# A change to a kernel

A Trainium2 kernel in raw Bass. Each change is traced through the code before it is run; then its result is given, and at the end why.

## The inputs

From the reference program:

~~~python
kernel_name = 'mk_conv_seq_d2_conv_nchw512_3c52a3'
~~~

The reference program's inputs, by name, type and shape:

~~~text
x: float32 [8, 512, 32, 32]
L0_conv_gn_scale: float32 [512]
L0_conv_gn_bias: float32 [512]
L0_conv_qkv_w: float32 [1536, 512]
L0_conv_qkv_b: float32 [1536]
L0_conv_proj_w: float32 [512, 512]
L0_conv_proj_b: float32 [512]
L1_conv_Wq: float32 [64, 512]
L1_conv_bq: float32 [64]
L1_conv_Wk: float32 [64, 512]
L1_conv_bk: float32 [64]
L1_conv_Wv: float32 [512, 512]
L1_conv_bv: float32 [512]
L1_conv_gamma: float32 [1]
~~~

## The kernel

This version passes the check below. Parts that the changes do not touch are left out, as marked.

~~~python
from contextlib import ExitStack
import concourse.bass as bass
from concourse import mybir
F32 = mybir.dt.float32
F32R = mybir.dt.float32r
I32 = mybir.dt.int32
ALU = mybir.AluOpType
ACT = mybir.ActivationFunctionType
AX_X = mybir.AxisListType.X
P = 128
B, C, N = 8, 512, 1024
KC = C // P
BANK = 512
HALVES = N // BANK
HEADS, HD = 8, 64
PAIRS = HEADS // 2
QT = N // P
KT = N // P
UNIT = 4
UQ = UNIT * P // 2
GROUP = 16
DQK = 64
EPS = 1e-5
S_BANK, T_BANK, O_BANK = 0, 4, 6
QK_ITEMS = 2 * PAIRS * HALVES
V_ITEMS = N // P
PJ_ITEMS = KC * HALVES
STEPS = HEADS * QT
UNITS = STEPS // UNIT
def layer0(nc, x, w_qkv, w_proj, gn_scale, gn_bias, b_qk, b_v, b_proj, eye, x1_dram):
    q_dram = [nc.dram_tensor(f"q_{p}_scratch", (C, N), F32, kind="Internal").ap() for p in ("hi", "lo")]
    k_dram = [nc.dram_tensor(f"k_{p}_scratch", (C, N), F32, kind="Internal").ap() for p in ("hi", "lo")]
    v_dram = nc.dram_tensor("v_scratch", (HEADS, N, HD), F32, kind="Internal").ap()
    with ExitStack() as ctx:
        def sb(name, shape, dt=F32):
            return ctx.enter_context(nc.sbuf_tensor(name, shape, dt))
        def sem(name):
            return ctx.enter_context(nc.semaphore(name))
        ps = ctx.enter_context(nc.psum_tensor("ps0", [P, 8, BANK], F32))
        wq = [sb(f"wqkv_{p}", [P, KC, 3 * C], F32R) for p in ("hi", "lo")]
        wp = [sb(f"wproj_{p}", [P, KC, C], F32R) for p in ("hi", "lo")]
        ho = [sb(f"ho_{p}", [P, KC, N], F32R) for p in ("hi", "lo")]
        q_st = sb("q_st", [P, 2, N], F32R)
        k_hh = sb("k_hh", [P, 2, N], F32R)
        k_ll = sb("k_ll", [P, 2, N], F32R)
# ... lines 46 to 48 left out
        qk_stage = [sb(f"qk_stage_{p}", [P, 2, BANK], F32R) for p in ("hi", "lo")]
        v_stage = sb("v_stage", [P, 2, BANK])
        xb = sb("xb", [P, KC, N])
# ... lines 52 to 55 left out
        bv_row = sb("bv_row", [P, C])
# ... lines 57 to 65 left out
        gn = sb("gn", [P, 64])
        bqk_sb, scale_sb, bias_sb, bproj_sb = par[:, 0:8], par[:, 8:12], par[:, 12:16], par[:, 16:20]
        consts_in = sem("consts_in")
        w_in = [sem(f"w_in_{i}") for i in range(4)]
        x_in = sem("x_in")
        w_hi_done = sem("w_hi_done")
        w_lo_done = sem("w_lo_done")
        setup_done = sem("setup_done")
        gn_chain = sem("gn_chain")
        gn_done = sem("gn_done")
        h_hi_done = sem("h_hi_done")
        h_lo_done = sem("h_lo_done")
        qkv_ready = sem("qkv_ready")
        qk_hi_done = sem("qk_hi_done")
        qk_lo_done = sem("qk_lo_done")
        v_done = sem("v_done")
        qk_stored = [sem(f"qk_stored_{i}") for i in range(2)]
        v_stored = [sem(f"v_stored_{i}") for i in range(2)]
        qk_loaded = [sem(f"qk_loaded_{i}") for i in range(2)]
# ... lines 85 to 96 left out
        o_done = sem("o_done")
        o_moved = [sem(f"o_moved_{i}") for i in range(2)]
        xr_in = sem("xr_in")
        pj_most = sem("pj_most")
        pj_ready = sem("pj_ready")
        pj_done = sem("pj_done")
        x1_stored = sem("x1_stored")
# ... lines 104 to 106 left out
        res = pt[:, 0, :, :].rearrange("p k n -> p (k n)").rearrange("p (j n) -> p j n", n=BANK)
        def x_tiles(b):
            return x[b].rearrange("(k p) n -> p k n", p=P)
        def starts(b, pair):
            return b * STEPS + pair * 2 * QT, b * UNITS + pair * 4
        def over_pairs(eng, b, body):
            body(*starts(b, 0), None, 0, True, False)
            with eng.Fori(0, PAIRS - 2) as middle:
                body(*starts(b, middle + 1), b * UNITS + middle * 4 + 2, middle + 1, False, False)
            body(*starts(b, PAIRS - 1), b * UNITS + (PAIRS - 2) * 4 + 2, PAIRS - 1, False, True)
        with nc.Block() as block:
            @block.sync
            def _(sp):
                sp.dma_start(xb[:], x_tiles(0)).then_inc(x_in, 16)
                sp.dma_start(ident[:], eye).then_inc(consts_in, 16)
                sp.dma_start(bqk_sb, b_qk).then_inc(consts_in, 16)
                sp.dma_start(scale_sb, gn_scale).then_inc(consts_in, 16)
                sp.dma_start(bias_sb, gn_bias).then_inc(consts_in, 16)
                sp.dma_start(bproj_sb, b_proj).then_inc(consts_in, 16)
                sp.dma_start(bv_row[:], b_v.broadcast_to([P, C])).then_inc(consts_in, 16)
                for block_of in range(4):
                    src = w_proj if block_of == 3 else w_qkv[:, block_of * C:(block_of + 1) * C]
                    sp.dma_start(w_raw[block_of], src.rearrange("(k p) o -> p k o", p=P)).then_inc(w_in[block_of], 16)
                def load_stacks(rows, e):
                    lo, hi = slice(0, HD), slice(HD, P)
                    for dst, src in ((q_st[lo, e, :], q_dram[0]), (q_st[hi, e, :], q_dram[1]),
                                     (k_hh[lo, e, :], k_dram[0]), (k_hh[hi, e, :], k_dram[0]),
                                     (k_ll[lo, e, :], k_dram[1]), (k_ll[hi, e, :], k_dram[1])):
                        sp.dma_start(dst.bitcast(F32), src[rows, :]).then_inc(qk_loaded[e], 16)
                def load_v(head, e):
                    sp.dma_start(v_sb[:, e, :, :], v_dram[head].rearrange("(t p) d -> p t d", p=P)).then_inc(v_loaded[e], 16)
                with sp.Fori(0, B) as b:
                    for i in range(QK_ITEMS):
                        tile, half = i // 2, i % 2
                        pair, dst = tile // 2, (q_dram, k_dram)[tile % 2]
                        sp.wait_ge(qk_lo_done, b * QK_ITEMS + i + 1)
                        for part in range(2):
                            sp.dma_start(dst[part][pair * P:(pair + 1) * P, half * BANK:(half + 1) * BANK],
                                         qk_stage[part][:, i % 2, :].bitcast(F32)).then_inc(qk_stored[i % 2], 16)
                        if i == 5:
                            for slot in range(2):
                                sp.wait_ge(qk_stored[slot], b * 16 * QK_ITEMS + 64)
                            for e in range(2):
                                load_stacks(slice(e * HD, (e + 1) * HD), e)
                    sp.wait_ge(h_lo_done, b * KC + KC)
                    sp.dma_start(xb[:], x_tiles((b + 1) % B)).then_inc(x_in, 16)
                    for i in range(V_ITEMS):
                        sp.wait_ge(v_done, b * V_ITEMS + i + 1)
                        sp.dma_start(v_dram[:, i * P:(i + 1) * P, :].rearrange("h p d -> p h d"),
                                     v_stage[:, i % 2, :].rearrange("p (h d) -> p h d", h=HEADS)).then_inc(v_stored[i % 2], 16)
                    v_count = sp.to_reg(b * 8 * V_ITEMS + 8 * V_ITEMS)
                    qk_count = sp.to_reg(b * 16 * QK_ITEMS + 16 * QK_ITEMS)
                    for slot in range(2):
                        sp.wait_ge(v_stored[slot], v_count)
                        sp.wait_ge(qk_stored[slot], qk_count)
                    for e in range(2):
                        load_v(e, e)
                    with sp.Fori(0, PAIRS - 1) as pair:
                        for e in range(2):
                            head = pair * 2 + 2 + e
                            rows = bass.ds(head * HD, HD)
                            scores_of = sp.to_reg(b * STEPS + pair * 2 * QT + (e + 1) * QT)
                            values_of = sp.to_reg(b * UNITS + pair * 4 + (e + 1) * 2)
                            sp.wait_ge(s_ready, scores_of)
                            load_stacks(rows, e)
                            sp.wait_ge(pv_ready, values_of)
                            load_v(head, e)
                    tiles = x_tiles(b)
                    sp.wait_ge(pv_ready, b * UNITS + UNITS - 1)
                    sp.dma_start(res.rearrange("p j n -> p (j n)").rearrange("p (k n) -> p k n", k=KC), tiles).then_inc(xr_in, 16)
            @block.gpsimd
            def _(pool):
                def move_unit(u, slot, head_pair, e, half):
                    if slot is not None:
                        pool.wait_ge(o_done, u + 1)
                    for part in range(2):
                        for c in range(2):
                            dst = ho[part][e * HD:(e + 1) * HD, bass.ds(head_pair, 1),
                                           half * BANK + c * UQ:half * BANK + (c + 1) * UQ]
                            src = o_stage[c * HD:(c + 1) * HD, slot, part:part + 1, :]
                            pool.dma_start(dst.bitcast(F32), src.bitcast(F32)).then_inc(o_moved[slot], 16)
                with pool.Fori(0, B) as b:
                    with pool.Fori(0, PAIRS) as pair:
                        for k in range(4):
                            move_unit(b * UNITS + pair * 4 + k, k % 2, pair, k // 2, k % 2)
                    for j in range(PJ_ITEMS):
                        o, half = j // 2, j % 2
                        pool.wait_ge(pj_done, b * PJ_ITEMS + j + 1)
                        pool.dma_start(x1_dram[b, o * P:(o + 1) * P, half * BANK:(half + 1) * BANK],
                                       res[:, j, :]).then_inc(x1_stored, 16)
                pool.wait_ge(x1_stored, B * PJ_ITEMS * 16)
            @block.scalar
            def _(act):
                def weights_hi(i):
                    act.wait_ge(w_in[i], 16)
                    nc.scalar.activation(w_parts[0][i], w_raw[i], ACT.Copy, scale=HD ** -0.5 if i == 0 else 1.0
                                         ).then_inc(w_hi_done, 1)
                def exp(s, t, u_par):
                    act.wait_ge(max_done, s + 1)
                    nc.scalar.activation(pr[:, t % 2, :],
                                         ps[:, S_BANK + 2 * (t % 2):S_BANK + 2 * (t % 2) + 2, :].rearrange("p a n -> p (a n)"),
                                         ACT.Exp, bias=neg_max[:, t % 4:t % 4 + 1], scale=1.0,
                                         accum_out=row_sum[:, u_par, t % UNIT:t % UNIT + 1]).then_inc(exp_done, 1)
                def bc_copy(u, par):
                    act.wait_ge(pv_ready, u + 1)
                    nc.scalar.activation(r_bc[:, par, :], ps[:, O_BANK + par, UQ:2 * UQ], ACT.Copy).then_inc(bc_done, 1)
                def pair_steps(s0, u0, back, pair, first, last):
                    for i in range(2 * QT):
                        act.wait_ge(t_ready, 2 * s0 + 2 * i + 1)
                        nc.scalar.activation(pt[:, (i // UNIT) % 2, 0:4, (i % UNIT) * P:(i % UNIT + 1) * P],
                                             ps[:, T_BANK, :].rearrange("p (k q) -> p k q", k=4), ACT.Copy).then_inc(t_act, 1)
                        if i % UNIT == UNIT - 1 and not (first and i < UNIT):
                            bc_copy(u0 + i // UNIT - 1, (i // UNIT - 1) % 2)
                        if not (last and i == 2 * QT - 1):
                            exp(s0 + i + 1, (i + 1) % QT, ((i + 1) // UNIT) % 2)
                def split_hi(b, k):
                    act.wait_ge(gn_done, b * KC + k + 1)
                    nc.scalar.activation(ho[0][:, k, :], xb[:, k, :], ACT.Identity, bias=bias_sb[:, k:k + 1],
                                         scale=1.0).then_inc(h_hi_done, 1)
                weights_hi(0)
                weights_hi(1)
                for k in range(KC):
                    split_hi(0, k)
                weights_hi(2)
                weights_hi(3)
                with act.Fori(0, B) as b:
                    for i in range(QK_ITEMS):
                        tile = i // 2
                        col = (tile % 2) * 4 + tile // 2
                        act.wait_ge(qkv_ready, b * (QK_ITEMS + V_ITEMS) + i + 1)
                        if i >= 2:
                            act.wait_ge(qk_stored[i % 2], b * 16 * QK_ITEMS + (i // 2) * 32)
                        nc.scalar.activation(qk_stage[0][:, i % 2, :], ps[:, S_BANK + i % 4, :], ACT.Identity,
                                             bias=bqk_sb[:, col:col + 1], scale=1.0).then_inc(qk_hi_done, 1)
                    exp(b * STEPS, 0, 0)
                    over_pairs(act, b, pair_steps)
                    bc_copy(b * UNITS + UNITS - 1, 1)
                    act.wait_ge(pj_most, b + 1)
                    for k in range(KC - 1):
                        split_hi(b + 1, k)
                    act.wait_ge(pj_ready, b * PJ_ITEMS + PJ_ITEMS)
                    split_hi(b + 1, KC - 1)
            @block.vector
            def _(dve):
                def weights_lo(i):
                    dve.wait_ge(w_hi_done, i + 1)
                    if i == 0:
                        last = nc.vector.scalar_tensor_tensor(w_parts[1][i], w_raw[i], HD ** -0.5, w_parts[0][i].bitcast(F32),
                                                              ALU.mult, ALU.subtract)
                    else:
                        last = nc.vector.tensor_tensor(w_parts[1][i], w_raw[i], w_parts[0][i].bitcast(F32), ALU.subtract)
                    last.then_inc(w_lo_done, 1)
                NEWTON = 4
                GN_LINKS = 16 + 3 * NEWTON
                sv = st[:].rearrange("p (s c) -> p s c", s=2)
                means = stt[:, 0:32].rearrange("p (g c) -> p g c", c=GROUP)
                sq3 = sq[:].rearrange("p (g c) -> p g c", c=GROUP)
                group_mean = gs[:, 2:4].unsqueeze(2).broadcast_to([P, 2, GROUP])
                var, root, tmp = gs[:, 4:6], gs[:, 6:8], gs[:, 8:10]
                def norm_stats(b, k, half):
                    if k == 0 and half == 0:
                        dve.wait_ge(x_in, b * 16 + 16)
                    last = nc.vector.bn_stats(bn6[:, k, half, :], xb[:, k, half * BANK:(half + 1) * BANK])
                    if k == KC - 1 and half == 1:
                        last.then_inc(gn_chain, 1)
                def norm_chain(b, part):
                    done = [(0, 6, 10, 12 + 3 * (NEWTON - 2), 12 + 3 * NEWTON)[part]]
                    def wait():
                        done[0] += 1
                        dve.wait_ge(gn_chain, b * GN_LINKS + done[0])
# ... lines 277 to 302 left out
                    if part in (2, 3):
# ... lines 304 to 309 left out
                        for _ in range(2 if part == 3 else NEWTON - 2):
                            wait()
                            nc.vector.tensor_tensor(tmp, root, root, ALU.mult).then_inc(gn_chain, 1)
                            wait()
                            nc.vector.tensor_tensor(tmp, tmp, var, ALU.mult).then_inc(gn_chain, 1)
                            wait()
                            nc.vector.scalar_tensor_tensor(root, tmp, 1.5, root, ALU.add, ALU.mult).then_inc(gn_chain, 1)
                    if part == 4:
                        wait()
                        nc.vector.tensor_copy(means, group_mean)
                        nc.vector.tensor_copy(stt[:, 32:64].rearrange("p (g c) -> p g c", c=GROUP),
                                              root.unsqueeze(2).broadcast_to([P, 2, GROUP])).then_inc(gn_chain, 1)
                        wait()
                        nc.vector.transpose(gn[:], stt[:]).then_inc(gn_chain, 1)
                        wait()
                        nc.vector.tensor_tensor(gn[:, 32:32 + KC], gn[:, 32:32 + KC], scale_sb, ALU.mult).then_inc(gn_chain, 1)
                        wait()
                def norm_apply(k):
                    nc.vector.tensor_scalar(xb[:, k, :], xb[:, k, :], gn[:, k:k + 1], gn[:, 32 + k:33 + k],
                                            ALU.subtract, ALU.mult).then_inc(gn_done, 1)
                def row_max(s, t):
                    dve.wait_ge(s_ready, s + 1)
                    nc.vector.tensor_reduce(neg_max[:, t % 4:t % 4 + 1],
                                            ps[:, S_BANK + 2 * (t % 2):S_BANK + 2 * (t % 2) + 2, :].rearrange("p a n -> p (a n)"),
                                            AX_X, ALU.max, negate=True).then_inc(max_done, 1)
                def inverse_sums(s, u, par):
# ... lines 336 to 339 left out
                    nc.vector.tensor_copy(r_rep[:].rearrange("p j (c d) -> p j c d", c=2),
                                          rv.unsqueeze(3).broadcast_to([P, 2, 2, HD])).then_inc(rep_done, 1)
                def unit_out(u, par, wait_stage, k_stage):
                    dve.wait_ge(bc_done, u + 1)
# ... lines 344 to 351 left out
                def pair_steps(s0, u0, back, pair, first, last):
                    for i in range(2 * QT):
# ... lines 354 to 363 left out
                                unit_out(u0 + k - 1, (k - 1) % 2, not (first and k <= 2),
                                         (u0 + former if first else back + 2 + former) * 32)
                        if last:
                            if i < 2 * KC:
                                norm_stats(b_next, i // 2, i % 2)
                            elif i < 2 * KC + 5:
                                norm_chain(b_next, i - 2 * KC)
                            elif i < 2 * QT - 1:
                                norm_apply(i - 2 * KC - 5)
                            else:
                                norm_apply(2)
                                norm_apply(3)
                def split_lo(b, k):
                    dve.wait_ge(h_hi_done, b * KC + k + 1)
                    nc.vector.scalar_tensor_tensor(ho[1][:, k, :], xb[:, k, :], bias_sb[:, k:k + 1], ho[0][:, k, :].bitcast(F32),
                                                   ALU.add, ALU.subtract).then_inc(h_lo_done, 1)
                def project_out(b, j):
                    dve.wait_ge(pj_ready, b * PJ_ITEMS + j + 1)
                    nc.vector.scalar_tensor_tensor(res[:, j, :], ps[:, j, :], bproj_sb[:, j // 2:j // 2 + 1], res[:, j, :],
                                                   ALU.add, ALU.add).then_inc(pj_done, 1)
                dve.wait_ge(consts_in, 96)
                nc.vector.tensor_scalar(par[:, 0:4], par[:, 0:4], HD ** -0.5, None, ALU.mult).then_inc(setup_done, 1)
                for k in range(KC):
                    for half in range(HALVES):
                        norm_stats(0, k, half)
                for part in range(5):
                    norm_chain(0, part)
                for k in range(KC):
                    norm_apply(k)
                dve.wait_ge(setup_done, 1)
                weights_lo(0)
                weights_lo(1)
                for k in range(KC):
                    split_lo(0, k)
                weights_lo(2)
                weights_lo(3)
                with dve.Fori(0, B) as b:
                    b_next = b + 1
                    for i in range(QK_ITEMS):
                        tile = i // 2
                        col = (tile % 2) * 4 + tile // 2
                        dve.wait_ge(qk_hi_done, b * QK_ITEMS + i + 1)
                        nc.vector.scalar_tensor_tensor(qk_stage[1][:, i % 2, :], ps[:, S_BANK + i % 4, :], bqk_sb[:, col:col + 1],
                                                       qk_stage[0][:, i % 2, :].bitcast(F32), ALU.add, ALU.subtract
                                                       ).then_inc(qk_lo_done, 1)
                    row_max(b * STEPS, 0)
                    for i in range(V_ITEMS):
                        dve.wait_ge(qkv_ready, b * (QK_ITEMS + V_ITEMS) + QK_ITEMS + i + 1)
                        if i >= 2:
                            dve.wait_ge(v_stored[i % 2], b * V_ITEMS * 8 + (i // 2) * 16)
                        nc.vector.tensor_tensor(v_stage[:, i % 2, :], ps[:, O_BANK + i % 2, :], bv_row[:], ALU.add).then_inc(v_done, 1)
                    for slot in range(2):
                        dve.wait_ge(v_stored[slot], b * V_ITEMS * 8 + V_ITEMS * 8)
                    over_pairs(dve, b, pair_steps)
                    unit_out(b * UNITS + UNITS - 1, 1, True, (b * UNITS + UNITS - 2) * 32)
# ... lines 419 to 424 left out
                    for j in range(4, PJ_ITEMS):
                        project_out(b, j)
                    dve.wait_ge(x1_stored, b * PJ_ITEMS * 16 + PJ_ITEMS * 16)
            @block.tensor
            def _(pe):
                THREE = ((0, 0), (0, 1), (1, 0))
                def scores(s, e, t):
                    for half in range(HALVES):
                        for n, k_parts in enumerate((k_hh, k_ll)):
                            last = nc.tensor.matmul(ps[:, S_BANK + 2 * (t % 2) + half, :], q_st[:, e, t * P:(t + 1) * P],
                                                    k_parts[:, e, half * BANK:(half + 1) * BANK], start=(n == 0), stop=(n == 1))
                    last.then_inc(s_ready, 1)
                def transposes(t):
                    for j in range(2):
                        for k in range(4):
                            last = nc.tensor.transpose(ps[:, T_BANK + j, k * P:(k + 1) * P],
                                                       pr[:, t % 2, (4 * j + k) * P:(4 * j + k + 1) * P], ident[:])
                        last.then_inc(t_ready, 1)
                def sums_across(par):
                    for j in range(2):
                        last = nc.tensor.transpose(ps[:, O_BANK + par, UQ + j * P:UQ + (j + 1) * P], r_rep[:, j, :], ident[:])
                    last.then_inc(pv_ready, 1)
                def values(par, e, k_tiles):
                    for k in k_tiles:
                        for c in range(2):
                            nc.tensor.matmul(ps[c * HD:(c + 1) * HD, O_BANK + par, 0:UQ], v_sb[:, e, k, :],
                                                    pt[:, par, k, c * UQ:(c + 1) * UQ], start=(k == 0), stop=(k == KT - 1))
                def pair_steps(s0, u0, back, pair, first, last):
                    for i in range(2 * QT):
# ... lines 454 to 462 left out
                        if not (first and i < UNIT):
                            k = i // UNIT - 1
                            if i % UNIT == 0:
# ... lines 466 to 468 left out
                                if not (first and k < 2):
                                    pe.wait_ge(o_done, u0 + k - 1 if first else back + k + 1)
                            values(k % 2, (k // 2) % 2, range(2 * (i % UNIT), 2 * (i % UNIT) + 2))
                            if i % UNIT == UNIT - 1:
# ... lines 473 to 475 left out
                        if not (first and i == 0):
                            pe.wait_ge(t_act, s0 + i)
                            pe.wait_ge(t_dve, s0 + i)
                        transposes(i % QT)
                def head_loads(s0, d):
                    return (s0 + 2 * QT * (d // 2)) // (2 * QT) + 1
                pe.wait_ge(w_lo_done, 2)
                with pe.Fori(0, B) as b:
                    for i in range(QK_ITEMS):
                        tile, half = i // 2, i % 2
                        col = ((tile % 2) * 4 + tile // 2) * P
                        if i >= 4:
                            pe.wait_ge(qk_lo_done, b * QK_ITEMS + i - 3)
                        for k in range(KC):
                            if i == 0:
                                pe.wait_ge(h_lo_done, b * KC + k + 1)
                            for n, (w, h) in enumerate(THREE):
                                last = nc.tensor.matmul(ps[:, S_BANK + i % 4, :], wq[w][:, k, col:col + P],
                                                        ho[h][:, k, half * BANK:(half + 1) * BANK],
                                                        start=(k == 0 and n == 0), stop=(k == KC - 1 and n == 2))
                        last.then_inc(qkv_ready, 1)
                    pe.wait_ge(qk_loaded[0], (b * PAIRS + 1) * 96)
                    pe.wait_ge(qk_lo_done, b * QK_ITEMS + QK_ITEMS)
                    scores(b * STEPS, 0, 0)
                    pe.wait_ge(w_lo_done, 4)
                    for i in range(V_ITEMS):
                        if i >= 2:
                            pe.wait_ge(v_done, b * V_ITEMS + i - 1)
                        for k in range(KC):
                            for n, (h, w) in enumerate(THREE):
                                last = nc.tensor.matmul(ps[:, O_BANK + i % 2, :], ho[h][:, k, i * P:(i + 1) * P],
                                                        wq[w][:, k, 2 * C:3 * C],
                                                        start=(k == 0 and n == 0), stop=(k == KC - 1 and n == 2))
                        last.then_inc(qkv_ready, 1)
                    over_pairs(pe, b, pair_steps)
                    pe.wait_ge(t_act, b * STEPS + STEPS)
                    pe.wait_ge(t_dve, b * STEPS + STEPS)
                    pe.wait_ge(o_done, b * UNITS + UNITS - 2)
                    values(1, 1, range(KT))
                    pe.wait_ge(rep_done, b * UNITS + UNITS)
                    sums_across(1)
                    for part, ks in ((0, range(0, KC - 1)), (1, range(KC - 1, KC))):
                        for slot in range(2):
                            pe.wait_ge(o_moved[slot], (b * UNITS + (UNITS - 4 if part == 0 else UNITS)) * 32)
                        for j in range(PJ_ITEMS):
                            o, half = j // 2, j % 2
                            if part == 0 and j == 6:
                                pe.wait_ge(o_done, b * UNITS + UNITS)
                            for k in ks:
                                for n, (w, h) in enumerate(THREE):
                                    last = nc.tensor.matmul(ps[:, j, :], wp[w][:, k, o * P:(o + 1) * P],
                                                            ho[h][:, k, half * BANK:(half + 1) * BANK],
                                                            start=(k == 0 and n == 0), stop=(k == KC - 1 and n == 2))
                            if part == 1:
                                last.then_inc(pj_ready, 1)
                        if part == 0:
                            last.then_inc(pj_most, 1)
                    pe.wait_ge(pj_done, b * PJ_ITEMS + 4)
def layer1(nc, x1_dram, w_qk, w_v, b_qk, b_v, gamma, eye, out):
    L1_STEPS, L1_UNITS = QT, QT // UNIT
    with ExitStack() as ctx:
        def sb(name, shape, dt=F32):
            return ctx.enter_context(nc.sbuf_tensor(name, shape, dt))
        def sem(name):
            return ctx.enter_context(nc.semaphore(name))
        ps = ctx.enter_context(nc.psum_tensor("ps1", [P, 8, BANK], F32))
        wqk = [sb(f"wqk_{p}", [P, KC, P], F32R) for p in ("hi", "lo")]
        wv = [sb(f"wv_{p}", [P, KC, C], F32R) for p in ("hi", "lo")]
        x_sb = sb("x_sb", [P, KC, N])
        xs = [sb(f"xs_{p}", [P, KC, N], F32R) for p in ("hi", "lo")]
        qk = [sb(f"qk_{p}", [P, N], F32R) for p in ("hi", "lo")]
        q_st = sb("l1_q_st", [P, N], F32R)
        k_hh = sb("l1_k_hh", [P, N], F32R)
        k_ll = sb("l1_k_ll", [P, N], F32R)
        vt = [sb(f"vt_{p}", [P, KT, C], F32R) for p in ("hi", "lo")]
        v_tmp = sb("v_tmp", [P, 3, BANK])
        pt = [sb(f"l1_pt_{p}", [P, KT, UNIT * P], F32R) for p in ("hi", "lo")]
# ... lines 553 to 558 left out
        bv_row = sb("l1_bv_row", [P, C])
# ... lines 560 to 563 left out
        bqk_sb, gamma_sb = par[:, 0:1], par[:, 1:2]
        consts_in = sem("l1_consts_in")
        w_in = sem("l1_w_in")
        x_in = sem("l1_x_in")
        w_hi_done = sem("l1_w_hi_done")
        setup_done = sem("l1_setup_done")
# ... lines 570 to 573 left out
        qk_lo_done = sem("l1_qk_lo_done")
# ... lines 575 to 593 left out
        OUTS = L1_UNITS * KC
        def x_tiles(b):
            return x1_dram[b].rearrange("(k p) n -> p k n", p=P)
        with nc.Block() as block:
# ... lines 598 to 622 left out
            def _(pool):
                with pool.Fori(0, B) as b:
                    for j in range(OUTS):
                        half, c = j // KC, j % KC
                        pool.wait_ge(o_done, b * OUTS + j + 1)
                        pool.dma_start(out[b, c * P:(c + 1) * P, half * BANK:(half + 1) * BANK],
                                       o_sb[:, j % 2, :]).then_inc(out_stored[j % 2], 16)
                for slot in range(2):
                    pool.wait_ge(out_stored[slot], B * OUTS * 8)
# ... lines 632 to 637 left out
                def split_hi(b):
                    act.wait_ge(x_in, b * 16 + 16)
                    for k in range(KC):
                        nc.scalar.activation(xs[0][:, k, :], x_sb[:, k, :], ACT.Copy).then_inc(x_hi_done, 1)
                def exp(s, t):
                    act.wait_ge(max_done, s + 1)
                    nc.scalar.activation(pr[:, t % 2, :],
                                         ps[:, S_BANK + 2 * (t % 2):S_BANK + 2 * (t % 2) + 2, :].rearrange("p a n -> p (a n)"),
                                         ACT.Exp, bias=neg_max[:, t % 4:t % 4 + 1], scale=1.0,
                                         accum_out=row_sum[:, t // UNIT, t % UNIT:t % UNIT + 1]).then_inc(exp_done, 1)
# ... lines 648 to 675 left out
                def split_lo(b):
                    for k in range(KC):
                        dve.wait_ge(x_hi_done, b * KC + k + 1)
                        nc.vector.tensor_tensor(xs[1][:, k, :], x_sb[:, k, :], xs[0][:, k, :].bitcast(F32),
                                                ALU.subtract).then_inc(x_lo_done, 1)
                def row_max(s, t):
                    dve.wait_ge(s_ready, s + 1)
                    nc.vector.tensor_reduce(neg_max[:, t % 4:t % 4 + 1],
                                            ps[:, S_BANK + 2 * (t % 2):S_BANK + 2 * (t % 2) + 2, :].rearrange("p a n -> p (a n)"),
                                            AX_X, ALU.max, negate=True).then_inc(max_done, 1)
# ... lines 686 to 738 left out
            def _(pe):
                THREE = ((0, 0), (0, 1), (1, 0))
                def scores(t):
                    for half in range(HALVES):
                        for n, k_parts in enumerate((k_hh, k_ll)):
                            last = nc.tensor.matmul(ps[:, S_BANK + 2 * (t % 2) + half, :], q_st[:, t * P:(t + 1) * P],
                                                    k_parts[:, half * BANK:(half + 1) * BANK], start=(n == 0), stop=(n == 1))
                    last.then_inc(s_ready, 1)
# ... lines 747 to 808 left out
def pt_raw_qk(pr):
    return pr[:].rearrange("p a n -> p (a n)")[:, 0:KC * P].rearrange("p (k o) -> p k o", k=KC)
def build(nc, arrays):
    def dram_in(name):
        return nc.dram_tensor(name, arrays[name].shape, F32, kind="ExternalInput").ap()
    t = {name: dram_in(name) for name in arrays}
    out = nc.dram_tensor("out", (B, C, N), F32, kind="ExternalOutput").ap()
    x1 = nc.dram_tensor("x1_scratch", (B, C, N), F32, kind="Internal").ap()
# ... lines 817 to 823 left out
    def cols(a):
        return np.ascontiguousarray(np.asarray(a).reshape(-1, P).T)
# ... lines 826 to 847 left out
~~~

## The check

Each version is built for the chip and then run in the instruction-level simulator with its race detector on. The run must end, and the outputs must be finite and agree with the reference within bounds. A version can fail by a data race, a semaphore race, a deadlock, NaN or inf, wrong values, a read of memory that it has not written, or a refusal by the build. The simulator fills memory that was never written with NaN and refuses most reads of bytes that still belong to an earlier tile.

## Change 1, to the kernel above

~~~diff
--- before.py
+++ after.py
@@ -97,7 +97,7 @@
         o_done = sem("o_done")
         o_moved = [sem(f"o_moved_{i}") for i in range(2)]
         xr_in = sem("xr_in")
-        pj_most = sem("pj_most")
+        pj_read = sem("pj_read")
         pj_ready = sem("pj_ready")
         pj_done = sem("pj_done")
         x1_stored = sem("x1_stored")
@@ -114,6 +114,8 @@
             with eng.Fori(0, PAIRS - 2) as middle:
                 body(*starts(b, middle + 1), b * UNITS + middle * 4 + 2, middle + 1, False, False)
             body(*starts(b, PAIRS - 1), b * UNITS + (PAIRS - 2) * 4 + 2, PAIRS - 1, False, True)
+        NEWTON = 4
+        GN_LINKS = 15 + 3 * NEWTON
         with nc.Block() as block:
             @block.sync
             def _(sp):
@@ -124,18 +126,23 @@
                 sp.dma_start(bias_sb, gn_bias).then_inc(consts_in, 16)
                 sp.dma_start(bproj_sb, b_proj).then_inc(consts_in, 16)
                 sp.dma_start(bv_row[:], b_v.broadcast_to([P, C])).then_inc(consts_in, 16)
-                for block_of in range(4):
+                for block_of in (2, 0, 1, 3):
                     src = w_proj if block_of == 3 else w_qkv[:, block_of * C:(block_of + 1) * C]
                     sp.dma_start(w_raw[block_of], src.rearrange("(k p) o -> p k o", p=P)).then_inc(w_in[block_of], 16)
-                def load_stacks(rows, e):
+                def load_stack(rows, e, n):
                     lo, hi = slice(0, HD), slice(HD, P)
-                    for dst, src in ((q_st[lo, e, :], q_dram[0]), (q_st[hi, e, :], q_dram[1]),
-                                     (k_hh[lo, e, :], k_dram[0]), (k_hh[hi, e, :], k_dram[0]),
-                                     (k_ll[lo, e, :], k_dram[1]), (k_ll[hi, e, :], k_dram[1])):
-                        sp.dma_start(dst.bitcast(F32), src[rows, :]).then_inc(qk_loaded[e], 16)
+                    dst, src = ((q_st[lo, e, :], q_dram[0]), (q_st[hi, e, :], q_dram[1]),
+                                (k_hh[lo, e, :], k_dram[0]), (k_hh[hi, e, :], k_dram[0]),
+                                (k_ll[lo, e, :], k_dram[1]), (k_ll[hi, e, :], k_dram[1]))[n]
+                    sp.dma_start(dst.bitcast(F32), src[rows, :]).then_inc(qk_loaded[e], 16)
                 def load_v(head, e):
                     sp.dma_start(v_sb[:, e, :, :], v_dram[head].rearrange("(t p) d -> p t d", p=P)).then_inc(v_loaded[e], 16)
                 with sp.Fori(0, B) as b:
+                    for i in range(V_ITEMS):
+                        sp.wait_ge(v_done, b * V_ITEMS + i + 1)
+                        sp.dma_start(v_dram[:, i * P:(i + 1) * P, :].rearrange("h p d -> p h d"),
+                                     v_stage[:, i % 2, :].rearrange("p (h d) -> p h d", h=HEADS)).then_inc(v_stored[i % 2], 16)
+                    v_count = sp.to_reg(b * 8 * V_ITEMS + 8 * V_ITEMS)
                     for i in range(QK_ITEMS):
                         tile, half = i // 2, i % 2
                         pair, dst = tile // 2, (q_dram, k_dram)[tile % 2]
@@ -143,24 +150,24 @@
                         for part in range(2):
                             sp.dma_start(dst[part][pair * P:(pair + 1) * P, half * BANK:(half + 1) * BANK],
                                          qk_stage[part][:, i % 2, :].bitcast(F32)).then_inc(qk_stored[i % 2], 16)
-                        if i == 5:
-                            for slot in range(2):
-                                sp.wait_ge(qk_stored[slot], b * 16 * QK_ITEMS + 64)
-                            for e in range(2):
-                                load_stacks(slice(e * HD, (e + 1) * HD), e)
-                    sp.wait_ge(h_lo_done, b * KC + KC)
-                    sp.dma_start(xb[:], x_tiles((b + 1) % B)).then_inc(x_in, 16)
-                    for i in range(V_ITEMS):
-                        sp.wait_ge(v_done, b * V_ITEMS + i + 1)
-                        sp.dma_start(v_dram[:, i * P:(i + 1) * P, :].rearrange("h p d -> p h d"),
-                                     v_stage[:, i % 2, :].rearrange("p (h d) -> p h d", h=HEADS)).then_inc(v_stored[i % 2], 16)
-                    v_count = sp.to_reg(b * 8 * V_ITEMS + 8 * V_ITEMS)
+                        if i in (1, 2):
+                            if i == 1:
+                                for slot in range(2):
+                                    sp.wait_ge(v_stored[slot], v_count)
+                            load_v(i - 1, i - 1)
+                        if 5 <= i < 11:
+                            if i == 5:
+                                for slot in range(2):
+                                    sp.wait_ge(qk_stored[slot], b * 16 * QK_ITEMS + 64)
+                            load_stack(slice(0, HD), 0, i - 5)
+                    for n in range(6):
+                        load_stack(slice(HD, P), 1, n)
+                    h_count = sp.to_reg(b * KC + KC)
                     qk_count = sp.to_reg(b * 16 * QK_ITEMS + 16 * QK_ITEMS)
                     for slot in range(2):
-                        sp.wait_ge(v_stored[slot], v_count)
                         sp.wait_ge(qk_stored[slot], qk_count)
-                    for e in range(2):
-                        load_v(e, e)
+                    sp.wait_ge(h_lo_done, h_count)
+                    sp.dma_start(xb[:], x_tiles((b + 1) % B)).then_inc(x_in, 16)
                     with sp.Fori(0, PAIRS - 1) as pair:
                         for e in range(2):
                             head = pair * 2 + 2 + e
@@ -168,7 +175,8 @@
                             scores_of = sp.to_reg(b * STEPS + pair * 2 * QT + (e + 1) * QT)
                             values_of = sp.to_reg(b * UNITS + pair * 4 + (e + 1) * 2)
                             sp.wait_ge(s_ready, scores_of)
-                            load_stacks(rows, e)
+                            for n in range(6):
+                                load_stack(rows, e, n)
                             sp.wait_ge(pv_ready, values_of)
                             load_v(head, e)
                     tiles = x_tiles(b)
@@ -185,10 +193,18 @@
                                            half * BANK + c * UQ:half * BANK + (c + 1) * UQ]
                             src = o_stage[c * HD:(c + 1) * HD, slot, part:part + 1, :]
                             pool.dma_start(dst.bitcast(F32), src.bitcast(F32)).then_inc(o_moved[slot], 16)
+                def norm_apply(k):
+                    nc.gpsimd.tensor_scalar(xb[:, k, :], xb[:, k, :], gn[:, k:k + 1], gn[:, 32 + k:33 + k],
+                                            ALU.subtract, ALU.mult).then_inc(gn_done, 1)
+                pool.wait_ge(gn_chain, GN_LINKS)
+                for k in range(KC):
+                    norm_apply(k)
                 with pool.Fori(0, B) as b:
                     with pool.Fori(0, PAIRS) as pair:
                         for k in range(4):
                             move_unit(b * UNITS + pair * 4 + k, k % 2, pair, k // 2, k % 2)
+                    for k in range(KC):
+                        norm_apply(k)
                     for j in range(PJ_ITEMS):
                         o, half = j // 2, j % 2
                         pool.wait_ge(pj_done, b * PJ_ITEMS + j + 1)
@@ -223,41 +239,41 @@
                     act.wait_ge(gn_done, b * KC + k + 1)
                     nc.scalar.activation(ho[0][:, k, :], xb[:, k, :], ACT.Identity, bias=bias_sb[:, k:k + 1],
                                          scale=1.0).then_inc(h_hi_done, 1)
+                weights_hi(2)
+                for k in range(KC):
+                    split_hi(0, k)
                 weights_hi(0)
                 weights_hi(1)
-                for k in range(KC):
-                    split_hi(0, k)
-                weights_hi(2)
                 weights_hi(3)
                 with act.Fori(0, B) as b:
                     for i in range(QK_ITEMS):
                         tile = i // 2
                         col = (tile % 2) * 4 + tile // 2
-                        act.wait_ge(qkv_ready, b * (QK_ITEMS + V_ITEMS) + i + 1)
+                        if i == QK_ITEMS - 2:
+                            exp(b * STEPS, 0, 0)
+                        act.wait_ge(qkv_ready, b * (QK_ITEMS + V_ITEMS) + V_ITEMS + i + 1)
                         if i >= 2:
                             act.wait_ge(qk_stored[i % 2], b * 16 * QK_ITEMS + (i // 2) * 32)
-                        nc.scalar.activation(qk_stage[0][:, i % 2, :], ps[:, S_BANK + i % 4, :], ACT.Identity,
+                        nc.scalar.activation(qk_stage[0][:, i % 2, :], ps[:, i % 8, :], ACT.Identity,
                                              bias=bqk_sb[:, col:col + 1], scale=1.0).then_inc(qk_hi_done, 1)
-                    exp(b * STEPS, 0, 0)
                     over_pairs(act, b, pair_steps)
                     bc_copy(b * UNITS + UNITS - 1, 1)
-                    act.wait_ge(pj_most, b + 1)
-                    for k in range(KC - 1):
+                    for k in range(KC):
+                        if k < KC - 1:
+                            act.wait_ge(pj_read, b * (KC - 1) + k + 1)
+                        else:
+                            act.wait_ge(pj_ready, b * PJ_ITEMS + PJ_ITEMS)
                         split_hi(b + 1, k)
-                    act.wait_ge(pj_ready, b * PJ_ITEMS + PJ_ITEMS)
-                    split_hi(b + 1, KC - 1)
             @block.vector
             def _(dve):
                 def weights_lo(i):
-                    dve.wait_ge(w_hi_done, i + 1)
+                    dve.wait_ge(w_hi_done, (2, 3, 1, 4)[i])
                     if i == 0:
                         last = nc.vector.scalar_tensor_tensor(w_parts[1][i], w_raw[i], HD ** -0.5, w_parts[0][i].bitcast(F32),
                                                               ALU.mult, ALU.subtract)
                     else:
                         last = nc.vector.tensor_tensor(w_parts[1][i], w_raw[i], w_parts[0][i].bitcast(F32), ALU.subtract)
                     last.then_inc(w_lo_done, 1)
-                NEWTON = 4
-                GN_LINKS = 16 + 3 * NEWTON
                 sv = st[:].rearrange("p (s c) -> p s c", s=2)
                 means = stt[:, 0:32].rearrange("p (g c) -> p g c", c=GROUP)
                 sq3 = sq[:].rearrange("p (g c) -> p g c", c=GROUP)
@@ -323,10 +339,6 @@
                         nc.vector.transpose(gn[:], stt[:]).then_inc(gn_chain, 1)
                         wait()
                         nc.vector.tensor_tensor(gn[:, 32:32 + KC], gn[:, 32:32 + KC], scale_sb, ALU.mult).then_inc(gn_chain, 1)
-                        wait()
-                def norm_apply(k):
-                    nc.vector.tensor_scalar(xb[:, k, :], xb[:, k, :], gn[:, k:k + 1], gn[:, 32 + k:33 + k],
-                                            ALU.subtract, ALU.mult).then_inc(gn_done, 1)
                 def row_max(s, t):
                     dve.wait_ge(s_ready, s + 1)
                     nc.vector.tensor_reduce(neg_max[:, t % 4:t % 4 + 1],
@@ -364,15 +376,12 @@
                                 unit_out(u0 + k - 1, (k - 1) % 2, not (first and k <= 2),
                                          (u0 + former if first else back + 2 + former) * 32)
                         if last:
-                            if i < 2 * KC:
-                                norm_stats(b_next, i // 2, i % 2)
-                            elif i < 2 * KC + 5:
-                                norm_chain(b_next, i - 2 * KC)
-                            elif i < 2 * QT - 1:
-                                norm_apply(i - 2 * KC - 5)
-                            else:
-                                norm_apply(2)
-                                norm_apply(3)
+                            if i % UNIT != UNIT - 1 or i == 2 * QT - 1:
+                                piece = i - i // UNIT
+                                if piece < 2 * KC:
+                                    norm_stats(b_next, piece // 2, piece % 2)
+                                else:
+                                    norm_chain(b_next, piece - 2 * KC)
                 def split_lo(b, k):
                     dve.wait_ge(h_hi_done, b * KC + k + 1)
                     nc.vector.scalar_tensor_tensor(ho[1][:, k, :], xb[:, k, :], bias_sb[:, k:k + 1], ho[0][:, k, :].bitcast(F32),
@@ -388,30 +397,29 @@
                         norm_stats(0, k, half)
                 for part in range(5):
                     norm_chain(0, part)
+                dve.wait_ge(setup_done, 1)
+                weights_lo(2)
                 for k in range(KC):
-                    norm_apply(k)
-                dve.wait_ge(setup_done, 1)
+                    split_lo(0, k)
                 weights_lo(0)
                 weights_lo(1)
-                for k in range(KC):
-                    split_lo(0, k)
-                weights_lo(2)
                 weights_lo(3)
                 with dve.Fori(0, B) as b:
                     b_next = b + 1
+                    for i in range(V_ITEMS):
+                        dve.wait_ge(qkv_ready, b * (QK_ITEMS + V_ITEMS) + i + 1)
+                        if i >= 2:
+                            dve.wait_ge(v_stored[i % 2], b * V_ITEMS * 8 + (i // 2) * 16)
+                        nc.vector.tensor_tensor(v_stage[:, i % 2, :], ps[:, i % 4, :], bv_row[:], ALU.add).then_inc(v_done, 1)
                     for i in range(QK_ITEMS):
                         tile = i // 2
                         col = (tile % 2) * 4 + tile // 2
+                        if i == QK_ITEMS - 2:
+                            row_max(b * STEPS, 0)
                         dve.wait_ge(qk_hi_done, b * QK_ITEMS + i + 1)
-                        nc.vector.scalar_tensor_tensor(qk_stage[1][:, i % 2, :], ps[:, S_BANK + i % 4, :], bqk_sb[:, col:col + 1],
+                        nc.vector.scalar_tensor_tensor(qk_stage[1][:, i % 2, :], ps[:, i % 8, :], bqk_sb[:, col:col + 1],
                                                        qk_stage[0][:, i % 2, :].bitcast(F32), ALU.add, ALU.subtract
                                                        ).then_inc(qk_lo_done, 1)
-                    row_max(b * STEPS, 0)
-                    for i in range(V_ITEMS):
-                        dve.wait_ge(qkv_ready, b * (QK_ITEMS + V_ITEMS) + QK_ITEMS + i + 1)
-                        if i >= 2:
-                            dve.wait_ge(v_stored[i % 2], b * V_ITEMS * 8 + (i // 2) * 16)
-                        nc.vector.tensor_tensor(v_stage[:, i % 2, :], ps[:, O_BANK + i % 2, :], bv_row[:], ALU.add).then_inc(v_done, 1)
                     for slot in range(2):
                         dve.wait_ge(v_stored[slot], b * V_ITEMS * 8 + V_ITEMS * 8)
                     over_pairs(dve, b, pair_steps)
@@ -476,37 +484,46 @@
                         if not (first and i == 0):
                             pe.wait_ge(t_act, s0 + i)
                             pe.wait_ge(t_dve, s0 + i)
+                        if first and i == 0:
+                            pe.wait_ge(qk_lo_done, b * QK_ITEMS + 14)
                         transposes(i % QT)
+                        if first and i == 0:
+                            pe.wait_ge(qk_lo_done, b * QK_ITEMS + 16)
                 def head_loads(s0, d):
                     return (s0 + 2 * QT * (d // 2)) // (2 * QT) + 1
-                pe.wait_ge(w_lo_done, 2)
+                pe.wait_ge(w_lo_done, 1)
                 with pe.Fori(0, B) as b:
+                    for i in range(V_ITEMS):
+                        if i >= 4:
+                            pe.wait_ge(v_done, b * V_ITEMS + i - 3)
+                        for k in range(KC):
+                            if i == 0:
+                                pe.wait_ge(h_lo_done, b * KC + k + 1)
+                            for n, (h, w) in enumerate(THREE):
+                                last = nc.tensor.matmul(ps[:, i % 4, :], ho[h][:, k, i * P:(i + 1) * P],
+                                                        wq[w][:, k, 2 * C:3 * C],
+                                                        start=(k == 0 and n == 0), stop=(k == KC - 1 and n == 2))
+                        last.then_inc(qkv_ready, 1)
+                    pe.wait_ge(w_lo_done, 3)
                     for i in range(QK_ITEMS):
                         tile, half = i // 2, i % 2
                         col = ((tile % 2) * 4 + tile // 2) * P
-                        if i >= 4:
-                            pe.wait_ge(qk_lo_done, b * QK_ITEMS + i - 3)
+                        if i < 4:
+                            pe.wait_ge(v_done, b * V_ITEMS + 5 + i)
+                        if i >= 8:
+                            pe.wait_ge(qk_lo_done, b * QK_ITEMS + i - 7)
+                        if i == QK_ITEMS - 2:
+                            pe.wait_ge(qk_lo_done, b * QK_ITEMS + 10)
+                            pe.wait_ge(qk_loaded[0], (b * PAIRS + 1) * 96)
+                            scores(b * STEPS, 0, 0)
                         for k in range(KC):
-                            if i == 0:
-                                pe.wait_ge(h_lo_done, b * KC + k + 1)
                             for n, (w, h) in enumerate(THREE):
-                                last = nc.tensor.matmul(ps[:, S_BANK + i % 4, :], wq[w][:, k, col:col + P],
+                                last = nc.tensor.matmul(ps[:, i % 8, :], wq[w][:, k, col:col + P],
                                                         ho[h][:, k, half * BANK:(half + 1) * BANK],
                                                         start=(k == 0 and n == 0), stop=(k == KC - 1 and n == 2))
                         last.then_inc(qkv_ready, 1)
-                    pe.wait_ge(qk_loaded[0], (b * PAIRS + 1) * 96)
-                    pe.wait_ge(qk_lo_done, b * QK_ITEMS + QK_ITEMS)
-                    scores(b * STEPS, 0, 0)
                     pe.wait_ge(w_lo_done, 4)
-                    for i in range(V_ITEMS):
-                        if i >= 2:
-                            pe.wait_ge(v_done, b * V_ITEMS + i - 1)
-                        for k in range(KC):
-                            for n, (h, w) in enumerate(THREE):
-                                last = nc.tensor.matmul(ps[:, O_BANK + i % 2, :], ho[h][:, k, i * P:(i + 1) * P],
-                                                        wq[w][:, k, 2 * C:3 * C],
-                                                        start=(k == 0 and n == 0), stop=(k == KC - 1 and n == 2))
-                        last.then_inc(qkv_ready, 1)
+                    pe.wait_ge(qk_lo_done, b * QK_ITEMS + 12)
                     over_pairs(pe, b, pair_steps)
                     pe.wait_ge(t_act, b * STEPS + STEPS)
                     pe.wait_ge(t_dve, b * STEPS + STEPS)
@@ -514,23 +531,22 @@
                     values(1, 1, range(KT))
                     pe.wait_ge(rep_done, b * UNITS + UNITS)
                     sums_across(1)
-                    for part, ks in ((0, range(0, KC - 1)), (1, range(KC - 1, KC))):
+                    for k in range(KC):
                         for slot in range(2):
-                            pe.wait_ge(o_moved[slot], (b * UNITS + (UNITS - 4 if part == 0 else UNITS)) * 32)
+                            pe.wait_ge(o_moved[slot], (b * UNITS + 4 * (k + 1)) * 32)
                         for j in range(PJ_ITEMS):
                             o, half = j // 2, j % 2
-                            if part == 0 and j == 6:
+                            if k == 0 and j == 6:
                                 pe.wait_ge(o_done, b * UNITS + UNITS)
-                            for k in ks:
-                                for n, (w, h) in enumerate(THREE):
-                                    last = nc.tensor.matmul(ps[:, j, :], wp[w][:, k, o * P:(o + 1) * P],
-                                                            ho[h][:, k, half * BANK:(half + 1) * BANK],
-                                                            start=(k == 0 and n == 0), stop=(k == KC - 1 and n == 2))
-                            if part == 1:
+                            for n, (w, h) in enumerate(THREE):
+                                last = nc.tensor.matmul(ps[:, j, :], wp[w][:, k, o * P:(o + 1) * P],
+                                                        ho[h][:, k, half * BANK:(half + 1) * BANK],
+                                                        start=(k == 0 and n == 0), stop=(k == KC - 1 and n == 2))
+                            if k == KC - 1:
                                 last.then_inc(pj_ready, 1)
-                        if part == 0:
-                            last.then_inc(pj_most, 1)
-                    pe.wait_ge(pj_done, b * PJ_ITEMS + 4)
+                        if k < KC - 1:
+                            last.then_inc(pj_read, 1)
+                    pe.wait_ge(pj_done, b * PJ_ITEMS + 1)
 def layer1(nc, x1_dram, w_qk, w_v, b_qk, b_v, gamma, eye, out):
     L1_STEPS, L1_UNITS = QT, QT // UNIT
     with ExitStack() as ctx:
~~~

### Trace

1. The diff, hunk by hunk.
- `pj_most` becomes `pj_read`.
- `NEWTON = 4` and `GN_LINKS = 15 + 3 * NEWTON` move to block level; the old constant was `16 + 3 * NEWTON`.
- sync: weights load in order 2, 0, 1, 3. V stores come before Q/K stores. `load_v` and `load_stack` are interleaved with the Q/K stores, and the `xb` reload moves later.
- gpsimd: gains `norm_apply` (reads `gn`, rewrites `xb`), once before the loop after `pool.wait_ge(gn_chain, GN_LINKS)`, and once per trip after `move_unit`.
- scalar: new weight order, `exp` ahead of Q/K item 14, Q/K in banks `i % 8`, `pj_read` waits.
- vector: `weights_lo` thresholds (2, 3, 1, 4). The last `wait()` of part 4 and `norm_apply` go. `norm_stats`/`norm_chain` move to the `piece` schedule. V comes first, in banks `i % 4`.
- tensor: V first, Q/K in 8 banks, early `scores`, projection with k outermost, final `pj_done` wait 8b + 1.

2. Weight order. Scalar now runs 2, 0, 1, 3, so `w_hi_done` is 1 for block 2, 2 for block 0, 3 for block 1 and 4 for block 3. The tuple `(2, 3, 1, 4)[i]` gives exactly that. Vector's `w_lo_done` becomes 1 after block 2, 3 after blocks 0 and 1. PE waits 1 before V (block 2), 3 before Q/K and 4 before `over_pairs`. These agree.

3. PSUM banks in the head of a trip. V item i ≥ 4 reuses bank i % 4 after `v_done` 8b + i - 3, which is item i - 4. Q/K item 0 uses bank 0, last used by V item 4, and waits `v_done` 8b + 5; item 3 waits 8b + 8. Item 8 waits `qk_lo_done` 16b + 1, which is item 0. Early `scores` writes banks 0 and 1, last holding items 8 and 9; `qk_lo_done` 16b + 10 covers both. Items 14 and 15 go to banks 6 and 7. Step-1 scores take banks 2 and 3 (items 10 and 11), and PE waits 16b + 12 first. `transposes(0)` takes banks 4 and 5 (items 12 and 13), behind 16b + 14. Later use of `O_BANK` follows the 16b + 16 wait. No collision in this stretch.

4. Does the early `exp` close a cycle? Scalar before item 14 needs `max_done`; vector's `row_max` precedes its wait for item 14. It needs `s_ready`, PE's `scores`, `qk_lo_done` 10 and `qk_loaded[0]` 96. Sync issues the six e = 0 loads at i = 5 to 10, needing `qk_lo_done` up to 11. Scalar produces items 0 to 13 without the exp. There is no cycle.

5. Are the early DRAM reads ordered? At i = 5 sync waits `qk_stored[slot]` at 256b + 64: items 0, 2 and 1, 3, two DMAs of 16 each. Items 4 and 5 also post there, yet scalar restages item 4 only at 64, so items 0 and 2 have landed by then. Pair 0's q and k are items 0 to 3. `load_v` waits for both full `v_stored` counts. Both are covered.

6. Legality of the moved `norm_apply`. GpSimd reads and writes `xb` and reads `gn`, all SBUF tensors, never PSUM. The scalar operands are [P, 1] columns `gn[:, k:k + 1]` and `gn[:, 32 + k:33 + k]`.

7. Who writes those columns, and what count announces it? Part 4 starts with `done` = 12 + 3 * 4 = 24, and each `wait()` adds one first:
- wait 25; two copies, the second with +1;
- wait 26; `transpose(gn, stt)` with +1;
- wait 27; `tensor_tensor(gn[:, 32:32 + KC], ...)` times `scale_sb`, with +1;
- formerly wait 28, now removed.

In the passing kernel wait 28 had to be met in batch 0, and the only increment between wait 27 and wait 28 is that of the scale multiply. Part 3 agrees: it starts at 18 and its two Newton rounds hold six waits, 19 to 24, each followed by one increment, the last being the 25th. Counting the single `bn_stats` increment as the first, a batch makes 28 increments, the old 16 + 12. Parts of `norm_chain` are left out, but wait 28 being satisfiable fixes at least 28, whatever they hold.

8. Is the constant 27 harmless, since only a wait was dropped? The removed text is a `wait()`, not a `.then_inc(gn_chain, 1)`; the increment on the multiply remains. So `pool.wait_ge(gn_chain, 27)` is met by the transpose. At that point vector's wait 27 also passes, and vector issues the in-place multiply on `gn[:, 32:36]`. GpSimd meanwhile starts `norm_apply(0)`, reading `gn[:, 32:33]`. Before the loop no other wait stands in gpsimd's stream. Nothing orders the read against that write: gpsimd may take the unscaled root or the scaled value. The Trainium skill's architecture overview says engines run in parallel and synchronise only through semaphores. This is an unordered read and write of the same SBUF bytes in batch 0.

9. Does any earlier program order rescue it? Vector's later `split_lo` waits `h_hi_done`, which follows `gn_done`, so it comes after the read. `consts_in` covers `scale_sb`, not `gn`. No other edge runs from the multiply to gpsimd. The suspicion stands.

10. Later batches. Waits become 27b + n while the increments are 28 per batch. At batch 1 the first wait is 28, already reached by batch 0, so part 0 no longer waits for its own `bn_stats`; every link is one short, then two short at batch 2. The skill's VectorE page states that its DRAIN does not make a same-engine read-after-write safe, so these are further races.

11. gpsimd's in-loop `norm_apply` has no `gn_chain` wait. Its preceding `pool.wait_ge(o_done, u + 1)` for the last unit follows vector's final `unit_out`, issued after the whole chain. The line that increments `o_done` is left out, so this place is not decided; it does not alter step 8.

12. Remaining places. Projection: `o_moved` at (16b + 4(k + 1)) * 32 gives two units per slot per pair, 64 per unit, hence 128 per pair per slot; this matches 4 * 32. `pj_read` counts 3 per batch and scalar waits 3b + k + 1. PE's end wait dropped to 8b + 1 leaves banks 1 to 3 to `h_lo_done` order, whose vector lines are partly left out.

13. Weighing. The first fault met is gpsimd's batch-0 read of `gn[:, 32:36]` against vector's scale multiply, unordered on every schedule because the wait is one count short. Wrong values could follow from the same slip, but the detector should report the conflicting access earlier. The forecast is a data race.

Verdict before the run: it fails with a data race (chance of passing: 4 in 100).

### Result

The version failed with a data race.

~~~text
RaceCondition: Single-core race (core 0)
READ(gn) without proper synchronization with prior op WRITE(gn) which is DVE instruction #41, but this READ is only synchronized with DVE instructions through #40.
Prior Instruction I-1184 : DVE TensorTensor wait:S[gn_chain]>=27 out=[dt.float32@gn_set+32:[[64, 128], [1, 4]]] in=[dt.float32@gn_set+32:[[64, 128], [1, 4]], dt.float32@par_set+8:[[20, 128], [1, 4]]] op=AluOpType.mult  update:S[gn_chain]++1
Current Instruction I-308 :  PL TensorScalarPtr wait:S[gn_chain]>=27 out=[dt.float32@xb_set:[[4096, 128], [1, 1024]]] in=[dt.float32@xb_set:[[4096, 128], [1, 1024]], dt.float32@gn_set:[[64, 128], [1, 1]], dt.float32@gn_set+32:[[64, 128], [1, 1]]] op0=AluOpType.subtract reverse0=False op1=AluOpType.mult reverse1=False apply_transpose=False is_tensor_scalar_addr=False is_scalar_tensor_tensor=False is_tensor_tensor_scan=False negate_second_output=False  update:S[gn_done]++1
~~~

## Trying a fix

Steps 7 and 8 found this fault: DVE I-1184, the multiply writing `gn` from column 32, is instruction #41 and makes the 28th increment; gpsimd's I-308 waits only for 27, so it is ordered through #40. Step 10's batch drift comes from the same constant.

~~~diff
--- before.py
+++ after.py
@@ -116,5 +116,5 @@
             body(*starts(b, PAIRS - 1), b * UNITS + (PAIRS - 2) * 4 + 2, PAIRS - 1, False, True)
         NEWTON = 4
-        GN_LINKS = 15 + 3 * NEWTON
+        GN_LINKS = 16 + 3 * NEWTON
         with nc.Block() as block:
             @block.sync
~~~

With 28, gpsimd's first `norm_apply` waits for the multiply, and each batch's chain waits start from the true count. The wait is reachable, as the multiply still increments. Vector needs no wait 28 itself: it does not read the product, and its next write of `gn` stands behind the next batch's chain waits, which count past 28. The remaining risk is the in-loop `norm_apply`: it is likely ordered by `o_done` of the final `unit_out`, behind the chain, but that increment is left out. The shortened `pj_done` wait is a smaller risk. Chance of passing: 88 in 100.

The patched version passed the check.

The run confirms that the constant 28 clears the reported race and that the check finds nothing behind it; the patched version was not run on a chip. The patch cures the fault and gives up no part of the change: gpsimd waits only for its last input. The in-loop `norm_apply` still has no `gn_chain` wait of its own. The forecast's reliance on `o_done` there is a guess at a left-out line, marked as likely.

## Why change 1 failed

The code decides it: where a wait alone orders a reader after a write, it must count that write's increment or one ordered after it. By the Trainium skill's architecture overview, engines synchronise only through semaphores, so a chip may normalise with the unscaled factor (not run). In the old kernel `norm_apply` stood on vector, behind that engine's own wait for the multiply.

The trace in hindsight. The forecast before the first run was right, and steps 7 and 8 decided it. Step 10's later-batch links were not run in the failing version, since the check stopped at the first pair; the patched version does not have them. Steps 11 and 12 left two doubts that touch unprinted lines: the in-loop `norm_apply` without a `gn_chain` wait, and the end wait at 8b + 1. The patched version keeps both, and the simulator with its race detector reported nothing against them.

To carry over. When a consumer moves to another engine and a wait is dropped from a semaphore chain, count the increments rather than the waits. The per-batch constant must equal the increments, and the consumer's threshold must be no lower than the count that the last writer posts, unless another edge orders the consumer after that writer.
